# A change to a kernel

A Trainium2 kernel in Tile for eight cores. Each change is traced through the code before it is run; then its result is given, and at the end why.

## The reference

~~~python
import numpy as np
import jax
import jax.numpy as jnp
def _softmax(x, axis=-1):
    return jax.nn.softmax(x, axis=axis)
def _gelu(x):
    return jax.nn.gelu(x, approximate=True)
def _silu(x):
    return jax.nn.silu(x)
def _sigmoid(x):
    return jax.nn.sigmoid(x)
def _layernorm(x, axis=-1, eps=1e-05):
    m = jnp.mean(x, axis=axis, keepdims=True)
    v = jnp.var(x, axis=axis, keepdims=True)
    return (x - m) / jnp.sqrt(v + eps)
def _scatter_add(tgt, idx, src, axis=0):
    return tgt.at[idx].add(src)
def _segment_sum(src, seg, n):
    return jax.ops.segment_sum(src, seg, n)
kernel_name = 'mk_adaln_d1_jaxref_r4_f8030c'
def setup_float32(seed: int=0):
    np.random.seed(seed)
    _w = jnp.asarray
    def _L0_attn_setup():
        import jax, jax.numpy as jnp
        import numpy as np
        BATCH, SEQ, D_MODEL, D_STATE = (4, 1024, 512, 256)
        key = jax.random.key(0)
        kx, kb, kc = jax.random.split(key, 3)
        x = jax.random.normal(kx, (BATCH, SEQ, D_MODEL), dtype=jnp.float32)
        B = jax.random.normal(kb, (D_STATE, D_MODEL), dtype=jnp.float32) * 0.01
        C = jax.random.normal(kc, (D_MODEL, D_STATE), dtype=jnp.float32) * 0.01
        D = jnp.zeros((D_MODEL,), dtype=jnp.float32)
        return {'x': x, 'B': B, 'C': C, 'D': D}
    _L0_attn_in = _L0_attn_setup()
    def _L0_ffn_setup():
        import jax, jax.numpy as jnp
        import numpy as np
        E = 8
        K = 2
        DIM = 512
        INTER = 352
        N_SHARED = 2
        STD = 0.02
        key = jax.random.key(0)
        ks = jax.random.split(key, 9)
        B, S = (2, 512)
        return {'x': jax.random.normal(ks[0], (B, S, DIM), dtype=jnp.float32), 'gate_w': jax.random.normal(ks[1], (E, DIM), dtype=jnp.float32) * STD, 'router_bias': jnp.zeros((E,), dtype=jnp.float32), 'W1': jax.random.normal(ks[2], (E, DIM, INTER), dtype=jnp.float32) * STD, 'W3': jax.random.normal(ks[3], (E, DIM, INTER), dtype=jnp.float32) * STD, 'W2': jax.random.normal(ks[4], (E, INTER, DIM), dtype=jnp.float32) * STD, 'sw1': jax.random.normal(ks[5], (N_SHARED * INTER, DIM), dtype=jnp.float32) * STD, 'sw3': jax.random.normal(ks[6], (N_SHARED * INTER, DIM), dtype=jnp.float32) * STD, 'sw2': jax.random.normal(ks[7], (DIM, N_SHARED * INTER), dtype=jnp.float32) * STD}
    _L0_ffn_in = _L0_ffn_setup()
    _L0_c = _w((lambda *s: np.random.randn(*s).astype(np.float32) * 0.05)(1, 512))
    _L0_wmod = _w((lambda *s: np.random.randn(*s).astype(np.float32) * 0.05)(512, 6 * 512) * 512 ** (-0.5))
    _d = {'L0_attn_x': _L0_attn_in['x'], 'L0_attn_B': _L0_attn_in['B'], 'L0_attn_C': _L0_attn_in['C'], 'L0_attn_D': _L0_attn_in['D'], 'L0_ffn_gate_w': _L0_ffn_in['gate_w'], 'L0_ffn_router_bias': _L0_ffn_in['router_bias'], 'L0_ffn_W1': _L0_ffn_in['W1'], 'L0_ffn_W3': _L0_ffn_in['W3'], 'L0_ffn_W2': _L0_ffn_in['W2'], 'L0_ffn_sw1': _L0_ffn_in['sw1'], 'L0_ffn_sw3': _L0_ffn_in['sw3'], 'L0_ffn_sw2': _L0_ffn_in['sw2'], 'L0_c': _L0_c, 'L0_wmod': _L0_wmod}
    _x0 = _d['L0_attn_x']
    _d['L0_attn_x'] = jax.random.normal(jax.random.fold_in(jax.random.key(0), 1), (1, 2048, 512), dtype=_x0.dtype)
    del _x0
    return _d
def reference_float32(L0_attn_x, L0_attn_B, L0_attn_C, L0_attn_D, L0_ffn_gate_w, L0_ffn_router_bias, L0_ffn_W1, L0_ffn_W3, L0_ffn_W2, L0_ffn_sw1, L0_ffn_sw3, L0_ffn_sw2, L0_c, L0_wmod):
    def _L0_attn_ref(x, B, C, D):
        import jax, jax.numpy as jnp
        import numpy as np
        BATCH, SEQ, D_MODEL, D_STATE = (4, 1024, 512, 256)
        state = jnp.tanh(jnp.einsum('bsd,nd->bsn', x, B))
        return jnp.einsum('bsn,dn->bsd', state, C) + D * x
    def _L0_ffn_ref(x, gate_w, router_bias, W1, W3, W2, sw1, sw3, sw2):
        import jax, jax.numpy as jnp
        import numpy as np
        E = 8
        K = 2
        DIM = 512
        INTER = 352
        N_SHARED = 2
        STD = 0.02
        B, S, D = x.shape
        X = x.reshape(-1, D)
        T = X.shape[0]
        logits = jnp.einsum('td,ed->te', X, gate_w)
        scores = jax.nn.sigmoid(logits)
        sel = scores + router_bias[None, :]
        _, idx = jax.lax.top_k(sel, K)
        w = jnp.take_along_axis(scores, idx, axis=1)
        w = w / jnp.clip(jnp.sum(w, axis=-1, keepdims=True), 1e-12)
        gate_full = jnp.zeros((T, E), dtype=w.dtype).at[jnp.arange(T)[:, None], idx].set(w)
        h1 = jnp.einsum('td,edh->eth', X, W1)
        h3 = jnp.einsum('td,edh->eth', X, W3)
        y = jnp.einsum('eth,ehd->etd', jax.nn.silu(h1) * h3, W2)
        out = jnp.einsum('etd,te->td', y, gate_full)
        shared = jnp.einsum('th,dh->td', jax.nn.silu(jnp.einsum('td,hd->th', X, sw1)) * jnp.einsum('td,hd->th', X, sw3), sw2)
        out = out + shared
        return out.reshape(B, S, D)
    x = L0_attn_x
    mod = (_silu(L0_c) @ L0_wmod).reshape(L0_c.shape[0], 6, 1, -1)
    sa, ca, ga, sb, cb, gb = (mod[:, 0], mod[:, 1], mod[:, 2], mod[:, 3], mod[:, 4], mod[:, 5])
    ga = (2 * (ga >= 0) - 1) * jnp.maximum(jnp.abs(ga), 0.25)
    gb = (2 * (gb >= 0) - 1) * jnp.maximum(jnp.abs(gb), 0.25)
    h = _layernorm(x, axis=-1) * (1 + ca) + sa
    x = x + ga * _L0_attn_ref(h, L0_attn_B, L0_attn_C, L0_attn_D)
    h = _layernorm(x, axis=-1) * (1 + cb) + sb
    x = x + gb * _L0_ffn_ref(h, L0_ffn_gate_w, L0_ffn_router_bias, L0_ffn_W1, L0_ffn_W3, L0_ffn_W2, L0_ffn_sw1, L0_ffn_sw3, L0_ffn_sw2)
    return x
_drawn_inputs = setup_float32
def setup_float32(seed=0):
    import zlib
    import numpy as np
    out = dict(_drawn_inputs(seed))
    spreads = {'L0_attn_D': (0.0, 0.325), 'L0_ffn_router_bias': (0.0, 0.8)}
    factors = {'L0_attn_B': 6.532,
     'L0_attn_C': 6.521,
     'L0_ffn_gate_w': 8.0,
     'L0_ffn_W1': 7.96,
     'L0_ffn_W3': 7.806,
     'L0_ffn_W2': 7.794,
     'L0_ffn_sw1': 3.999,
     'L0_ffn_sw3': 3.911,
     'L0_ffn_sw2': 3.904}
    for name, (base, spread) in spreads.items():
        noise = np.random.default_rng([zlib.crc32(name.encode()), seed]).standard_normal(out[name].shape)
        drawn = base * np.exp(spread * noise) if base else spread * noise
        out[name] = jnp.asarray(drawn.astype(out[name].dtype))
    for name, factor in factors.items():
        out[name] = (out[name] * factor).astype(out[name].dtype)
    return out
def setup_inputs():
    return {k: jnp.asarray(v).astype(jnp.bfloat16) for k, v in setup_float32(0).items()}
def reference(**inputs):
    out = reference_float32(**{k: v.astype(jnp.float32) for k, v in inputs.items()})
    return jax.tree.map(lambda v: v.astype(jnp.bfloat16), out)
~~~

## The kernel

This version passes the check below.

~~~python
from concourse import mybir
import concourse.bass as bass
from concourse.libnrt import PhysicalAddress, get_dma_mask_from_physical, logical_to_physical_core_id
BF = mybir.dt.bfloat16
F32 = mybir.dt.float32
I32 = mybir.dt.int32
ACT = mybir.ActivationFunctionType
ALU = mybir.AluOpType
PE = mybir.EngineType.PE
ENGINES = {PE, mybir.EngineType.Activation, mybir.EngineType.DVE, mybir.EngineType.SP, mybir.EngineType.Pool}
G8 = [list(range(8))]
T = 256
D = 512
E = 8
HID = 352
SH = 704
MO = (0, 128, 224)
def input_shard_spec():
    every = ("core_a", "core_b", "hbm")
    return {"L0_attn_x": (None, every, None), "L0_wmod": (None, every)}
def kernel(tc, ins, outs):
    nc = tc.nc
    v, s, g, pe = nc.vector, nc.scalar, nc.gpsimd, nc.tensor
    out = outs[0]
    with (
        tc.sbuf_pool(name="keep", bufs=1) as K,
        tc.sbuf_pool(name="work", bufs=3) as W,
        tc.psum_pool(name="ps", bufs=1) as PS,
        tc.manual_schedule(engines=ENGINES),
    ):
        banks = [PS.tile([128, 512], F32, name=f"bank{i}") for i in range(8)]
        def f2(i):
            return banks[i][:].rearrange("p (i f) -> p i f", i=2)
        def b4(i):
            return banks[i][:].bitcast(BF).rearrange("p (c f) -> p c f", c=4)
        c_sb = K.tile([128, 4], BF, name="c_sb")
        wm = K.tile([128, 4, 384], BF, name="wm")
        x_sb = K.tile([128, 2, D], BF, name="x_sb")
        b_sb = K.tile([128, 2, D], BF, name="b_sb")
        ct_sb = K.tile([128, 4, 256], BF, name="ct_sb")
        d_row = K.tile([4, 128], BF, name="d_row")
        gw_sb = K.tile([8, D], BF, name="gw_sb")
        rb_bc = K.tile([128, E], BF, name="rb_bc")
        swT = [K.tile([128, 4, SH], BF, name=f"swT{i}") for i in range(2)]
        sw2T = K.tile([128, 6, D], BF, name="sw2T")
        w1 = [K.tile([128, 4, HID], BF, name=f"w1_{e}") for e in range(E)]
        w3 = [K.tile([128, 4, HID], BF, name=f"w3_{e}") for e in range(E)]
        w2 = [K.tile([128, 3, D], BF, name=f"w2_{e}") for e in range(E)]
        ident = K.tile([128, 128], BF, name="ident")
        ones = K.tile([128, 128], BF, name="ones")
        upper = K.tile([128, 128], BF, name="upper")
        iota_r = K.tile([128, 256], BF, name="iota_r")
        mhalf = K.tile([128, 2], F32, name="mhalf")
        warm = K.tile([128, 2], F32, name="warm")
        wsrc = ins["L0_wmod"][:, :].rearrange("(p k) n -> p k n", k=4)
        xsrc = ins["L0_attn_x"][0].rearrange("(a p) d -> p a d", p=128)
        nc.sync.dma_start(out=c_sb[:], in_=ins["L0_c"][0].rearrange("(p k) -> p k", k=4))
        v.memset(warm[:], 0.0)
        s.dma_start(out=wm[:, 0:2], in_=wsrc[:, 0:2])
        s.activation(warm[:, 0:1], warm[:, 1:2], ACT.Sigmoid)
        nc.sync.dma_start(out=wm[:, 2:4], in_=wsrc[:, 2:4])
        s.dma_start(out=x_sb[:, 0], in_=xsrc[:, 0])
        nc.sync.dma_start(out=x_sb[:, 1], in_=xsrc[:, 1])
        nc.sync.dma_start(out=b_sb[:], in_=ins["L0_attn_B"][:, :].rearrange("(a p) d -> p a d", p=128))
        nc.sync.dma_start(out=ct_sb[:], in_=ins["L0_attn_C"][:, :].rearrange("(a p) n -> p a n", p=128))
        nc.sync.dma_start(out=gw_sb[:], in_=ins["L0_ffn_gate_w"][:, :])
        nc.sync.dma_start(out=d_row[:], in_=ins["L0_attn_D"][:].rearrange("(c p) -> c p", p=128))
        nc.sync.dma_start(out=rb_bc[:], in_=ins["L0_ffn_router_bias"][:].unsqueeze(0).to_broadcast([128, E]))
        v.memset(ident[:], 0.0)
        g.affine_select(out=ident[:], in_=ident[:], compare_op=ALU.not_equal, fill=1.0, base=0, pattern=[[-1, 128]], channel_multiplier=1)
        v.memset(ones[:], 1.0)
        v.memset(mhalf[:], -0.5)
        g.affine_select(out=upper[:], in_=ones[:], compare_op=ALU.is_gt, fill=0.0, base=0, pattern=[[1, 128]], channel_multiplier=-1)
        g.iota(iota_r[:], pattern=[[1, 256]], base=1, channel_multiplier=0, allow_small_or_imprecise_dtypes=True)
        hs = K.tile([128, 4, 3], BF, name="hs")
        v.memset(hs[:], 1.0)
        for e in range(E):
            v.memset(w2[e][0:32, 2, :], 0.0)
        hgs = {}
        hgb = [K.tile([128, 4, 256], BF, name=f"hg{i}") for i in range(3)]
        slb = [K.tile([128, 3, 256], BF, name=f"sl{i}") for i in range(2)]
        h3b = [K.tile([128, 3, 256], BF, name=f"h3{i}") for i in range(2)]
        for t in slb + h3b + hgb[:2]:
            g.memset(t[:], 0.0)
        v.memset(hgb[2][:], 0.0)
        def spin(n, bk=7):
            for _ in range(n):
                pe.matmul(banks[bk][:, 0:128], ones[:], ones[:], start=True, stop=True)
        sg = K.tile([128, 4], F32, name="sg")
        scf = K.tile([128, 4], F32, name="scf")
        sc = K.tile([128, 4, 2], BF, name="sc")
        s.activation(sg[:], c_sb[:], ACT.Sigmoid)
        v.tensor_tensor(scf[:], sg[:], c_sb[:], ALU.mult)
        v.tensor_copy(sc[:, :, 0], scf[:])
        v.tensor_tensor(sc[:, :, 1], scf[:], sc[:, :, 0], ALU.subtract)
        def rstd(js, mv, rs):
            v.tensor_scalar(rs, mv[:, js, 1], 1e-5, None, ALU.add)
            g.tensor_tensor(rs, rs, mhalf[:, js], ALU.pow)
        def shift(js, mv, rs, nm):
            v.scalar_tensor_tensor(nm, mv[:, js, 0], -1.0, rs, ALU.mult, ALU.mult)
        def flip(dst_bank, src, quarters):
            for q, (r, c) in enumerate(quarters):
                pe.transpose(banks[dst_bank][:].bitcast(BF)[:, q * 128:(q + 1) * 128], src[:, r, c * 128:(c + 1) * 128], ident[:])
            return banks[dst_bank][:].bitcast(BF)[:, 0:128 * len(quarters)]
        def split(hi, lo, full):
            v.tensor_copy(hi, full)
            v.tensor_tensor(lo, full, hi, ALU.subtract)
        spin(26)
        mp = banks[0][:, 0:6].rearrange("p (q i) -> p q i", i=2)
        for q in range(3):
            for k in range(4):
                pe.matmul(mp[:, q, :], wm[:, k, q * 128:(q + 1) * 128], sc[:, k, :], start=(k == 0), stop=(k == 3))
        mine = K.tile([128, 3], F32, name="mine")
        mods = K.tile([128, 8, 3], F32, name="mods")
        hold = v.tensor_reduce(mine[:], mp[:], mybir.AxisListType.X, ALU.add)
        with tc.collective(replica_groups=G8, shared_outs=[mods[:]], sems=1) as cc:
            (recv,) = cc.sems
            inc = cc.remote_dma_broadcast_einops(mods[:], mine[:], remote_sem=recv, repeat="R p f -> S p R f")
            cc.wait_inc(recv, inc, acquire=[mods[:]])
        def after(dma, inst):
            tc.add_manual_dep(dma.ins, inst.ins.name, mybir.DependencyInfo(mybir.DependencyClass.Sync, mybir.DependencyReason.DATA), reason="the broadcast first")
        def load13(e):
            q = nc.sync.dma_start(out=w1[e][:], in_=ins["L0_ffn_W1"][e].rearrange("(c p) h -> p c h", p=128))
            nc.sync.dma_start(out=w3[e][:], in_=ins["L0_ffn_W3"][e].rearrange("(c p) h -> p c h", p=128))
            return q
        def load2(e):
            nc.sync.dma_start(out=w2[e][:, 0:2, :], in_=ins["L0_ffn_W2"][e, 0:256, :].rearrange("(c p) d -> p c d", p=128))
            nc.sync.dma_start(out=w2[e][32:128, 2, :], in_=ins["L0_ffn_W2"][e, 256:352, :])
        after(load13(0), hold)
        for i, n in enumerate(("L0_ffn_sw1", "L0_ffn_sw3")):
            nc.sync.dma_start_transpose(out=swT[i][:], in_=ins[n][:, :])
        nc.sync.dma_start_transpose(out=sw2T[:, 0:5, :], in_=ins["L0_ffn_sw2"][:, 0:640])
        nc.sync.dma_start_transpose(out=sw2T[:, 5, :], in_=ins["L0_ffn_sw2"][:, 576:704])
        for e in range(1, E):
            load13(e)
        for e in range(4):
            load2(e)
        st1 = K.tile([128, 2, 6], F32, name="st1")
        mv1 = K.tile([128, 2, 2], F32, name="mv1")
        rn = K.tile([128, 2, 2], F32, name="rn")
        rnh = K.tile([128, 2, 2, 2], BF, name="rnh")
        xT = K.tile([128, 2, 4, 128], BF, name="xT")
        bT = K.tile([128, 4, 256], BF, name="bT")
        bcT = K.tile([128, 4, 256], BF, name="bcT")
        cT = K.tile([128, 2, D], BF, name="cT")
        gwT = K.tile([128, 4, E], BF, name="gwT")
        d_f = K.tile([128, 4], F32, name="d_f")
        rn_bc = K.tile([128, 2, T], F32, name="rn_bc")
        GT = K.tile([128, 2, E, 256], BF, name="GT")
        half = GT[:].rearrange("p j e s -> p j (e s)")
        xf = half[:, 0].bitcast(F32).rearrange("p (j d) -> p j d", j=2)
        pr = f2(5)
        for j in range(2):
            v.bn_stats(st1[:, j, :], x_sb[:, j, :])
            s.copy(xT[:, j], flip(3 + j, x_sb, [(j, c) for c in range(4)]).rearrange("p (c t) -> p c t", c=4))
        for j in range(2):
            v.bn_aggr(mv1[:, j, :], st1[:, j, :])
        rstd(slice(0, 2), mv1, rn[:, 0, :])
        spin(4)
        for h in range(2):
            q = flip(1 + h, b_sb, [(a, c) for c in (2 * h, 2 * h + 1) for a in range(2)]).rearrange("p (c n) -> p c n", c=2)
            (s.copy if h else v.tensor_copy)(bT[:, 2 * h:2 * h + 2, :], q)
        pt = banks[0][:, 16:64].bitcast(BF)
        for c in range(4):
            pe.transpose(pt[:, c * E:(c + 1) * E], gw_sb[:, c * 128:(c + 1) * 128], ident[0:8, 0:8])
        pe.transpose(pt[:, 32:36], d_row[:], ident[0:4, 0:4])
        v.tensor_copy(gwT[:], pt[:, 0:32].rearrange("p (c e) -> p c e", c=4))
        v.tensor_copy(d_f[:], pt[:, 32:36])
        def pre(w, first, last):
            for n in range(2):
                for c in (2, 3, 0, 1):
                    pe.matmul(pr[:, n, :].rearrange("p (j t) -> p j t", j=2), w[:, c, n * 128:(n + 1) * 128], xT[:, :, c, :], start=(first and c == 2 and n == 0), stop=(last and c == 1), skip_group_check=True)
        pre(bT, True, False)
        shift(slice(0, 2), mv1, rn[:, 0, :], rn[:, 1, :])
        split(rnh[:, 0], rnh[:, 1], rn[:])
        m6 = mods[:].rearrange("p r f -> p (r f)").rearrange("p (j c) -> p j c", c=4)
        for c in (2, 3, 0, 1):
            if c < 2:
                v.tensor_scalar(bcT[:, c, :], bT[:, c, :], m6[:, 1, c:c + 1], None, ALU.mult)
            else:
                s.activation(bcT[:, c, :], bT[:, c, :], ACT.Copy, scale=m6[:, 1, c:c + 1])
        for i in range(2):
            for j in range(2):
                for h in range(2):
                    pe.matmul(banks[6][:, i * 256 + j * 128:i * 256 + j * 128 + 128], rnh[:, h, i, j:j + 1].to_broadcast([128, 128]), ident[:], start=(h == 0), stop=(h == 1))
        s.copy(rn_bc[:], f2(6))
        pre(bcT, False, True)
        split(hs[:, :, 1], hs[:, :, 2], m6[:, 0, :])
        q3 = banks[0][:, 80:86].rearrange("p (n k) -> p n k", n=2)
        gv = K.tile([128, 6, 4], F32, name="gv")
        gh = K.tile([128, 2, 6, 4], BF, name="gh")
        sgn = K.tile([128, 2, 4], F32, name="sgn")
        dc = K.tile([128, 4], F32, name="dc")
        qr = K.tile([128, 2, 2], F32, name="qr")
        top_ = K.tile([128, 2, 4], F32, name="top_")
        g.tensor_scalar(top_[:], m6[:, 2::3, :], 0.25, None, ALU.max)
        g.tensor_scalar(gv[:, 0:2, :], m6[:, 2::3, :], -0.25, None, ALU.min)
        g.tensor_scalar(sgn[:], m6[:, 2::3, :], 0.0, None, ALU.is_ge)
        g.tensor_tensor(top_[:], top_[:], gv[:, 0:2, :], ALU.subtract)
        g.tensor_scalar(dc[:], m6[:, 1, :], 1.0, None, ALU.add)
        g.tensor_tensor(top_[:], top_[:], sgn[:], ALU.mult)
        g.tensor_tensor(dc[:], dc[:], d_f[:], ALU.mult)
        g.tensor_tensor(gv[:, 0:2, :], gv[:, 0:2, :], top_[:], ALU.add)
        g.tensor_tensor(gv[:, 3, :], d_f[:], m6[:, 0, :], ALU.mult)
        g.tensor_tensor(gv[:, 2, :], dc[:], gv[:, 0, :], ALU.mult)
        g.tensor_copy(gh[:, 0, 0:4], gv[:, 0:4])
        g.tensor_tensor(gh[:, 1, 0:4], gv[:, 0:4], gh[:, 0, 0:4], ALU.subtract)
        one_c = gv[:, 4, :]
        gmf = K.tile([128, 4, E], F32, name="gmf")
        gm = K.tile([128, 2, 4, E], BF, name="gm")
        sbp = gh[:, :, 5, :]
        g.tensor_scalar(one_c, m6[:, 4, :], 1.0, None, ALU.add)
        g.tensor_tensor(gmf[:], gwT[:], one_c.unsqueeze(2).to_broadcast([128, 4, E]), ALU.mult)
        for hi, lo, full in ((gm[:, 0], gm[:, 1], gmf[:]), (gh[:, 0, 5, :], gh[:, 1, 5, :], m6[:, 3, :]), (gh[:, 0, 4, :], gh[:, 1, 4, :], one_c)):
            g.tensor_copy(hi, full)
            g.tensor_tensor(lo, full, hi, ALU.subtract)
        uf = K.tile([128, 2, T], F32, name="uf")
        stf = uf
        shi = K.tile([128, 2, T], BF, name="shi")
        slo = K.tile([128, 2, T], BF, name="slo")
        g_bc = K.tile([128, 3, D], F32, name="g_bc")
        wx = xf
        def spread(i, bk, evict=True, to=None):
            for c in range(4):
                for h in range(2):
                    pe.matmul(banks[bk][:, c * 128:(c + 1) * 128], gh[:, h, i, c:c + 1].to_broadcast([128, 128]), ident[:], start=(h == 0 and (evict or c == 0)), stop=(h == 1 and evict), skip_group_check=not evict)
            if evict:
                s.copy(g_bc[:, i, :] if to is None else to, banks[bk][:])
        def hat(j):
            s.activation(xf[:, j, :], x_sb[:, j, :], ACT.Identity, bias=rn[:, 1, j:j + 1], scale=rn[:, 0, j:j + 1])
        def flip_c(n):
            q = flip(3 + n, ct_sb, [(a, n) for a in range(4)])
            s.copy(cT[:, n, :], q)
        hat(0)
        for n in range(2):
            flip_c(n)
        for n in range(2):
            for c in range(4):
                pe.matmul(q3[:, n, :], bT[:, c, n * 128:(n + 1) * 128], hs[:, c, :], start=(n == 0 and c == 0), stop=False, skip_group_check=True)
            for c in range(4):
                pe.matmul(q3[:, n, 0:1], bcT[:, c, n * 128:(n + 1) * 128], hs[:, c, 0:1], start=False, stop=(c == 3), skip_group_check=True)
        spread(2, 1)
        for n in range(2):
            v.tensor_tensor(uf[:, n, :], pr[:, n, :], rn_bc[:, 0, :], ALU.mult)
        v.tensor_copy(qr[:, :, 0], q3[:, :, 0])
        v.tensor_reduce(qr[:, :, 1], q3[:, :, 1:3], mybir.AxisListType.X, ALU.add)
        for n in range(2):
            v.scalar_tensor_tensor(uf[:, n, :], rn_bc[:, 1, :], qr[:, n, 0:1], uf[:, n, :], ALU.mult, ALU.add)
        for n in range(2):
            s.activation(stf[:, n, :], uf[:, n, :], ACT.Tanh, bias=qr[:, n, 1:2])
            v.tensor_copy(shi[:, n, :], stf[:, n, :])
        spread(3, 6, False)
        spread(0, 2)
        hat(1)
        for n in range(2):
            v.tensor_tensor(slo[:, n, :], stf[:, n, :], shi[:, n, :], ALU.subtract)
        g.tensor_tensor(wx[:, 0, :], xf[:, 0, :], g_bc[:, 2, :], ALU.mult)
        g.tensor_tensor(wx[:, 0, :], wx[:, 0, :], x_sb[:, 0, :], ALU.add)
        g.tensor_tensor(wx[:, 1, :], xf[:, 1, :], g_bc[:, 2, :], ALU.mult)
        g.tensor_tensor(wx[:, 1, :], wx[:, 1, :], x_sb[:, 1, :], ALU.add)
        for j in range(2):
            if j:
                spread(3, 7, False)
            for i, st in enumerate((shi, slo)):
                for n in range(2):
                    pe.matmul(banks[6 + j][:], st[:, n, j * 128:(j + 1) * 128], cT[:, n, :], start=False, stop=(i == 1 and n == 1), skip_group_check=True)
        x1 = K.tile([128, 2, D], F32, name="x1")
        x1hi = xT[:].rearrange("p j c t -> p j (c t)")
        x1lo = bT[:].rearrange("p (j c) t -> p j (c t)", j=2)
        x1T = half[:, 1].rearrange("p (i c t) -> p i c t", i=2, c=4)
        x2 = bcT[:].rearrange("p (j c) t -> p j (c t)", j=2)
        st2 = K.tile([128, 2, 6], F32, name="st2")
        mv2 = K.tile([128, 2, 2], F32, name="mv2")
        rs2 = K.tile([128, 2], F32, name="rs2")
        nm2 = K.tile([128, 2], F32, name="nm2")
        lg = banks[0][:, 64:80].rearrange("p (j e) -> p j e", j=2)
        lq = banks[0][:, 88:104].rearrange("p (j e) -> p j e", j=2)
        for c in range(4):
            for h in range(2):
                pe.matmul(lq[:, 0, :], ones[:], gm[:, h, c, :], start=(c == 0 and h == 0), stop=(c == 3 and h == 1), skip_group_check=True)
        for c in range(4):
            for h in range(2):
                pe.matmul(lq[:, 1, :], sbp[:, h, c:c + 1].to_broadcast([128, 128]), gwT[:, c, :], start=False, stop=(c == 3 and h == 1), skip_group_check=True)
        qs = K.tile([128, 2, E], F32, name="qs")
        la = K.tile([128, 2, E], F32, name="la")
        def scaled(j):
            v.tensor_tensor(x1[:, j, :], banks[6 + j][:], g_bc[:, 0, :], ALU.mult)
        def added(j):
            v.tensor_tensor(x1[:, j, :], x1[:, j, :], wx[:, j, :], ALU.add)
            s.copy(x1hi[:, j, :], x1[:, j, :])
        def moments(j):
            v.bn_aggr(mv2[:, j, :], st2[:, j, :])
            rstd(slice(j, j + 1), mv2, rs2[:, j:j + 1])
        def low(j):
            g.tensor_tensor(x1lo[:, j, :], x1[:, j, :], x1hi[:, j, :], ALU.subtract)
        def high(j):
            v.tensor_scalar(x2[:, j, :], x1[:, j, :], mv2[:, j, 0:1], rs2[:, j:j + 1], ALU.subtract, ALU.mult)
        def flip_x1(i, src_, j, bk):
            q = flip(bk, src_, [(j, c) for c in range(4)]).rearrange("p (c t) -> p c t", c=4)
            (v.tensor_copy if (i, j) == (1, 1) else s.copy)(x1T[:, i, :, j * 128:(j + 1) * 128], q)
        def logits(i, h):
            for j in range(2):
                for c in range(4):
                    pe.matmul(lg[:, j, :], x1T[:, i, c, j * 128:(j + 1) * 128], gm[:, h, c, :], start=(i == 0 and h == 0 and j == 0 and c == 0), stop=(i == 1 and c == 3), skip_group_check=True)
        h2T = K.tile([128, 4, T], BF, name="h2T")
        def out2(j):
            tj = slice(j * 128, (j + 1) * 128)
            qs_ = [flip(5 + h, x2, [(j, 2 * h), (j, 2 * h + 1)]).rearrange("p (c t) -> p c t", c=2) for h in range(2)]
            for c in range(4):
                if c < 2:
                    v.tensor_scalar(h2T[:, c, tj], qs_[0][:, c, :], one_c[:, c:c + 1], m6[:, 3, c:c + 1], ALU.mult, ALU.add)
                else:
                    s.activation(h2T[:, c, tj], qs_[1][:, c - 2, :], ACT.Identity, bias=m6[:, 3, c:c + 1], scale=one_c[:, c:c + 1])
        bcs = [t[:].rearrange("p a f -> p (a f)").bitcast(F32) for t in (b_sb, ct_sb)]
        h2 = K.tile([128, 2, D], BF, name="h2")
        h2f = uf[:].rearrange("p n t -> p (n t)")
        def rows(j):
            g.tensor_tensor(h2f, x2[:, j, :], bcs[0], ALU.mult)
            g.tensor_tensor(h2[:, j, :], h2f, bcs[1], ALU.add)
        scaled(0)
        spread(4, 2, to=bcs[0])
        spread(5, 3, to=bcs[1])
        added(0)
        v.bn_stats(st2[:, 0, :], x1[:, 0, :])
        moments(0)
        spread(1, 2)
        spin(8, 4)
        flip_x1(0, x1hi, 0, 1)
        scaled(1)
        high(0)
        added(1)
        low(0)
        spin(6, 4)
        out2(0)
        v.bn_stats(st2[:, 1, :], x1[:, 1, :])
        moments(1)
        low(1)
        v.tensor_copy(qs[:], lq)
        flip_x1(0, x1hi, 1, 3)
        flip_x1(1, x1lo, 0, 7)
        high(1)
        rows(0)
        rows(1)
        ss = K.tile([128, 6, T], BF, name="ss")
        sls = {}
        UP = (2, 3, 4, 5, 6, 1)
        SO = (0, 128, 256, 384, 512, 576)
        def up(a, js=None):
            p = f2(UP[a])
            for j in ((0, 1) if js is None else js):
                tj = slice(0, T) if js is None else slice(j * 128, (j + 1) * 128)
                for i in range(2):
                    for c in range(4):
                        pe.matmul(p[:, i, tj], swT[i][:, c, SO[a]:SO[a] + 128], h2T[:, c, tj], start=(c == 0 and (js is None or (j == 0 and i == 0))), stop=(c == 3), skip_group_check=js is not None)
                if js is None:
                    break
        def up_silu(a):
            sls[a] = W.tile([128, T], BF, name="sl")
            s.activation(sls[a][:], f2(UP[a])[:, 0, :], ACT.Silu)
        def up_mul(a):
            v.tensor_tensor(ss[:, a, :], sls.pop(a)[:], f2(UP[a])[:, 1, :], ALU.mult)
        scores = K.tile([128, 2, E], F32, name="scores")
        for a in (0, 1, 2, 5):
            up(a, (0,))
        logits(0, 0)
        logits(0, 1)
        out2(1)
        flip_x1(1, x1lo, 1, 7)
        for j in range(2):
            shift(slice(j, j + 1), mv2, rs2[:, j:j + 1], nm2[:, j:j + 1])
        for j in range(2):
            v.scalar_tensor_tensor(la[:, j, :], qs[:, 0, :], nm2[:, j:j + 1], qs[:, 1, :], ALU.mult, ALU.add)
        up(0, (1,))
        logits(1, 0)
        up(1, (1,))
        up(2, (1,))
        up(5, (1,))
        for j in range(2):
            v.scalar_tensor_tensor(la[:, j, :], lg[:, j, :], rs2[:, j:j + 1], la[:, j, :], ALU.mult, ALU.add)
        s.activation(scores[:], la[:], ACT.Sigmoid)
        s.activation(warm[:, 0:1], scores[:, 0, 0:1], ACT.Silu)
        sel = K.tile([128, 2, E], F32, name="sel")
        top = K.tile([128, 2, 8], F32, name="top")
        mask = K.tile([128, 2, E], F32, name="mask")
        maskb = K.tile([128, 2, E], BF, name="maskb")
        gates = K.tile([128, 2, E], F32, name="gates")
        den = K.tile([128, 2], F32, name="den")
        posm = K.tile([128, 2, E], F32, name="posm")
        v.tensor_tensor(sel[:], scores[:], rb_bc[:].unsqueeze(1).to_broadcast([128, 2, E]), ALU.add)
        for j in range(2):
            v.max(top[:, j, :], sel[:, j, :])
        for j in range(2):
            v.tensor_scalar(mask[:, j, :], sel[:, j, :], top[:, j, 1:2], None, ALU.is_ge)
        v.tensor_copy(maskb[:], mask[:])
        up(3)
        p = banks[0][:, 96:112].rearrange("p (j e) -> p j e", j=2)
        pc = banks[0][:, 128:136]
        for j in range(2):
            pe.matmul(pc, ones[:], maskb[:, j, :], start=(j == 0), stop=(j == 1))
        pe.matmul(p[:, 0, :], upper[:], maskb[:, 0, :], start=True, stop=True)
        pe.matmul(p[:, 1, :], ones[:], maskb[:, 0, :], start=True, stop=False)
        pe.matmul(p[:, 1, :], upper[:], maskb[:, 1, :], start=False, stop=True)
        up(4)
        counts = K.tile([1, 3 * E + 3], I32, name="counts")
        cnt = counts[:, 0:3 * E].rearrange("o (a e) -> o a e", e=E)
        for i, k in enumerate((1, 256, 2)):
            v.memset(counts[:, 3 * E + i:3 * E + i + 1], k)
        cntf = K.tile([1, 2, E], F32, name="cntf")
        v.tensor_scalar(cnt[:, 0, :], pc[0:1, :], 1.0, None, ALU.max)
        v.scalar_tensor_tensor(posm[:], p, 1.0, mask[:], ALU.add, ALU.mult)
        for i, lim in enumerate((0.0, 128.0)):
            v.tensor_scalar(cntf[:, i, :], pc[0:1, :], lim, 255.0, ALU.is_gt, ALU.mult)
        v.tensor_scalar(cnt[:, 1:3, :], cntf[:], 1.0, None, ALU.add)
        PT = K.tile([128, 2, E, 256], BF, name="PT")
        def onehot(e):
            for j in range(2):
                v.tensor_scalar(PT[:, j, e, :], iota_r[:], posm[:, j, e:e + 1], None, ALU.is_equal)
        def gated(e):
            for j in range(2):
                v.tensor_scalar(GT[:, j, e, :], iota_r[:], posm[:, j, e:e + 1], gates[:, j, e:e + 1], ALU.is_equal, ALU.mult)
        onehot(0)
        onehot(1)
        for a in range(3):
            up_silu(a)
            up_mul(a)
        v.tensor_tensor(gates[:], scores[:], mask[:], ALU.mult)
        v.tensor_reduce(den[:], gates[:], mybir.AxisListType.X, ALU.add)
        onehot(2)
        v.tensor_scalar(den[:], den[:], 1e-12, None, ALU.max)
        v.reciprocal(den[:], den[:])
        up_silu(3)
        up_mul(3)
        for j in range(2):
            v.tensor_scalar(gates[:, j, :], gates[:, j, :], den[:, j:j + 1], None, ALU.mult)
        ACTE = mybir.EngineType.Activation
        _, regs = nc.values_load_multi_w_load_instructions(
            counts[:], engines=(PE, ACTE), min_val=1, max_val=256,
            skip_runtime_bounds_check_because="clamped to 1..256 on the Vector engine: a count of 256 tokens, or 1 / 256")
        n_sh, y_sh, a_sh, a_y = {}, ({}, {}), {}, {}
        def extent(to, e, i):
            to[e] = pe.shape_register(i * E + e)
            pe.move_shape([to[e]], [[(regs[3 * E], regs[i * E + e])]])
        def extent_act(e):
            a_sh[e] = s.shape_register(e), s.shape_register(E + e)
            one, n = regs[3 * E], regs[e]
            s.move_shape([a_sh[e][0]], [[(one, n)]])
            s.move_shape([a_sh[e][1]], [[(regs[3 * E + 1], regs[3 * E + 2]), (one, n)]])
            a_y[e] = s.shape_register(2 * E + e)
            s.move_shape([a_y[e]], [[(one, regs[2 * E + e])]])
        ring = {"l": [2, 3, 4, 5, 6], "n": 0}
        def nb():
            b = ring["l"][ring["n"] % len(ring["l"])]
            ring["n"] += 1
            return b
        def acc(dh, t):
            return f2(7)[:, t, :] if dh == 0 else f2(t)[:, 0, :]
        def shared2(dh):
            for a in range(6):
                lo = 0 if a < 5 else 64
                for t in range(2):
                    pe.matmul(acc(dh, t), ss[lo:128, a, t * 128:(t + 1) * 128], sw2T[lo:128, a, dh * 256:dh * 256 + 256], start=(a == 0 and (dh == 1 or t == 0)), stop=False, skip_group_check=True)
        S = K.tile([128, 2, E, 2, 128], BF, name="S")
        se = [K.tile([128, 3, 256], BF, name=f"se{e}")[:] for e in range(E)]
        def gather(e):
            extent(n_sh, e, 0)
            extent_act(e)
            hg = hgs[e] = hgb[e % 3]
            for c2 in range(2):
                p = f2(nb())
                for i in range(2):
                    c = 2 * c2 + i
                    for j in range(2):
                        pe.matmul(p[:, i, :].shape_from_register(n_sh[e]), h2[:, j, c * 128:(c + 1) * 128], PT[:, j, e, :].shape_from_register(n_sh[e]), start=(j == 0), stop=(j == 1))
                s.activation(hg[:, 2 * c2:2 * c2 + 2, :].shape_from_register(a_sh[e][1]), p.shape_from_register(a_sh[e][1]), ACT.Copy)
        def expand(e):
            hg = hgs[e]
            for j in range(2):
                extent(y_sh[j], e, 1 + j)
            sl, h3 = slb[e % 2], h3b[e % 2]
            for m in range(3):
                p = f2(nb())
                for i, w in enumerate((w1, w3)):
                    for c in range(4):
                        pe.matmul(p[:, i, :].shape_from_register(n_sh[e]), w[e][:, c, MO[m]:MO[m] + 128], hg[:, c, :].shape_from_register(n_sh[e]), start=(c == 0), stop=(c == 3))
                s.activation(sl[:, m, :].shape_from_register(a_sh[e][0]), p[:, 0, :].shape_from_register(a_sh[e][0]), ACT.Silu)
                s.activation(h3[:, m, :].shape_from_register(a_sh[e][0]), p[:, 1, :].shape_from_register(a_sh[e][0]), ACT.Copy)
        gather(0)
        onehot(3)
        up_silu(4)
        up_mul(4)
        gather(1)
        up_silu(5)
        up_mul(5)
        onehot(4)
        for e in range(4):
            gated(e)
        for e in range(E):
            expand(e)
            if e + 2 < E:
                gather(e + 2)
            v.tensor_tensor(se[e], slb[e % 2][:], h3b[e % 2][:], ALU.mult)
            if e + 5 < E:
                onehot(e + 5)
            if e < 2:
                gated(4 + 2 * e)
                gated(5 + 2 * e)
            if e == 2:
                for j in range(2):
                    nc.sync.dma_start_transpose(out=S[:, j].rearrange("p e k t -> p (e k) t"), in_=GT[:, j].rearrange("p e s -> p (e s)"))
                for e2 in range(4, E):
                    load2(e2)
            if e == 4:
                shared2(0)
            if e == 5:
                shared2(1)
        ys = {}
        def contract(dh, e):
            ds = slice(dh * 256, dh * 256 + 256)
            y = ys[dh, e] = W.tile([128, 2, 256], BF, name="y", bufs=10)
            p = f2(nb())
            for j in range(2):
                for k in range(3):
                    pe.matmul(p[:, j, :].shape_from_register(y_sh[j][e]), se[e][:, k, j * 128:(j + 1) * 128], w2[e][:, k, ds].shape_from_register(y_sh[j][e]), start=(k == 0), stop=(k == 2))
            (v.tensor_copy if e % 2 else s.copy)(y[:, 0, :], p[:, 0, :])
            s.activation(y[:, 1, :].shape_from_register(a_y[e]), p[:, 1, :].shape_from_register(a_y[e]), ACT.Copy)
        def combine(dh, e, ts):
            y = ys[dh, e]
            for j in range(2):
                for t in ts:
                    pe.matmul(acc(dh, t).shape_from_register(y_sh[j][e]), S[:, t, e, j, :], y[:, j, :].shape_from_register(y_sh[j][e]), start=False, stop=(e == 7 and j == 1), skip_group_check=True)
        fin = [K.tile([128, 2, 256], BF, name=f"fin{dh}") for dh in range(2)]
        every = [K.tile([128, 7, 2, 256], BF, name=f"every{dh}") for dh in range(2)]
        def finish(dh, ts):
            ds = slice(dh * 256, dh * 256 + 256)
            tmp = [W.tile([128, 256], F32, name="tmp", bufs=2) for _ in ts]
            for i, t in enumerate(ts):
                v.tensor_tensor(tmp[i][:], acc(dh, t), g_bc[:, 1, ds], ALU.mult)
            for i, t in enumerate(ts):
                (v if i == len(ts) - 1 else g).tensor_tensor(fin[dh][:, t, :], tmp[i][:], x1[:, t, ds], ALU.add)
        def send(k, dh, t0, t1):
            ds = slice(dh * 256, dh * 256 + 256)
            rows = out[0, :, ds].rearrange("(r t p) d -> p r t d", r=8, p=128)
            got, mine_ = every[dh], fin[dh]
            for arm in tc.SwitchCoreId([mybir.EngineType.Pool, mybir.EngineType.SP]):
                rank = arm.logical % 8
                phys = [logical_to_physical_core_id(arm.logical - rank + r, arm.node_id_4, trn_type="TRN2") for r in range(8)]
                lanes = [get_dma_mask_from_physical(p, phys[0]) for p in phys]
                if rank:
                    to = PhysicalAddress.from_phys(phys[0], node_id=arm.node_id_4)
                    cc.remote_dma(got[:, rank - 1, t0:t1].rearrange("p t f -> p (t f)"), mine_[:, t0:t1].rearrange("p t f -> p (t f)"), remote_sem=cc.sems[k], pid=to.pnc, routing_id=to.rid, dma_engine_mask=lanes[rank])
                else:
                    if k == 0:
                        cc.wait_entry_barrier(synchronizes=[t[:] for t in every])
                    nc.sync.dma_start(out=rows[:, 0, t0:t1], in_=mine_[:, t0:t1])
                    cc.wait_inc(cc.sems[k], sum(m.bit_count() for m in lanes[1:]), acquire=[got[:, :, t0:t1]])
                    for t in range(t0, t1):
                        nc.sync.dma_start(out=rows[:, 1:8, t], in_=got[:, :, t])
        cc_cm = tc.collective(replica_groups=G8, shared_outs=[t[:] for t in every], sems=3)
        cc = cc_cm.__enter__()
        steps = [(dh, e) for dh in range(2) for e in range(E)]
        AHEAD = 2
        for st in steps[:AHEAD]:
            contract(*st)
        for i, st in enumerate(steps):
            if i + AHEAD < len(steps):
                contract(*steps[i + AHEAD])
            combine(*st, (0,) if st[0] else (0, 1))
            if st == (0, E - 1):
                finish(0, (0, 1))
                send(0, 0, 0, 2)
        finish(1, (0,))
        send(1, 1, 0, 1)
        for e in range(E):
            combine(1, e, (1,))
        finish(1, (1,))
        send(2, 1, 1, 2)
        cc_cm.__exit__(None, None, None)
~~~

## The check

Each version is built for the chip and then run in the instruction-level simulator with its race detector on. The run must end, and the outputs must be finite and agree with the reference within bounds. A version can fail by a data race, a semaphore race, a deadlock, NaN or inf, wrong values, a read of memory that it has not written, or a refusal by the build. The simulator fills memory that was never written with NaN and refuses most reads of bytes that still belong to an earlier tile. Tile gives a tile its slot at its first write; tiles of one tag take their slots in the order in which the code first writes them, while other ready work may be reordered; a deadlock over slots is found when the kernel is built.

## Change 1, to the kernel above

~~~diff
--- before.py
+++ after.py
@@ -231,15 +231,14 @@
         def flip_c(n):
             q = flip(3 + n, ct_sb, [(a, n) for a in range(4)])
             s.copy(cT[:, n, :], q)
-        hat(0)
-        for n in range(2):
-            flip_c(n)
         for n in range(2):
             for c in range(4):
                 pe.matmul(q3[:, n, :], bT[:, c, n * 128:(n + 1) * 128], hs[:, c, :], start=(n == 0 and c == 0), stop=False, skip_group_check=True)
             for c in range(4):
                 pe.matmul(q3[:, n, 0:1], bcT[:, c, n * 128:(n + 1) * 128], hs[:, c, 0:1], start=False, stop=(c == 3), skip_group_check=True)
-        spread(2, 1)
+        hat(0)
+        for n in range(2):
+            flip_c(n)
         for n in range(2):
             v.tensor_tensor(uf[:, n, :], pr[:, n, :], rn_bc[:, 0, :], ALU.mult)
         v.tensor_copy(qr[:, :, 0], q3[:, :, 0])
@@ -249,6 +248,7 @@
         for n in range(2):
             s.activation(stf[:, n, :], uf[:, n, :], ACT.Tanh, bias=qr[:, n, 1:2])
             v.tensor_copy(shi[:, n, :], stf[:, n, :])
+        spread(2, 1)
         spread(3, 6, False)
         spread(0, 2)
         hat(1)
@@ -328,13 +328,14 @@
         flip_x1(0, x1hi, 0, 1)
         scaled(1)
         high(0)
-        added(1)
+        v.tensor_tensor(x1[:, 1, :], x1[:, 1, :], wx[:, 1, :], ALU.add)
         low(0)
-        spin(6, 4)
-        out2(0)
         v.bn_stats(st2[:, 1, :], x1[:, 1, :])
         moments(1)
         low(1)
+        spin(6, 4)
+        out2(0)
+        s.copy(x1hi[:, 1, :], x1[:, 1, :])
         v.tensor_copy(qs[:], lq)
         flip_x1(0, x1hi, 1, 3)
         flip_x1(1, x1lo, 0, 7)
@@ -392,7 +393,6 @@
         for j in range(2):
             v.tensor_scalar(mask[:, j, :], sel[:, j, :], top[:, j, 1:2], None, ALU.is_ge)
         v.tensor_copy(maskb[:], mask[:])
-        up(3)
         p = banks[0][:, 96:112].rearrange("p (j e) -> p j e", j=2)
         pc = banks[0][:, 128:136]
         for j in range(2):
@@ -400,6 +400,7 @@
         pe.matmul(p[:, 0, :], upper[:], maskb[:, 0, :], start=True, stop=True)
         pe.matmul(p[:, 1, :], ones[:], maskb[:, 0, :], start=True, stop=False)
         pe.matmul(p[:, 1, :], upper[:], maskb[:, 1, :], start=False, stop=True)
+        up(3)
         up(4)
         counts = K.tile([1, 3 * E + 3], I32, name="counts")
         cnt = counts[:, 0:3 * E].rearrange("o (a e) -> o a e", e=E)
@@ -417,21 +418,16 @@
                 v.tensor_scalar(PT[:, j, e, :], iota_r[:], posm[:, j, e:e + 1], None, ALU.is_equal)
         def gated(e):
             for j in range(2):
-                v.tensor_scalar(GT[:, j, e, :], iota_r[:], posm[:, j, e:e + 1], gates[:, j, e:e + 1], ALU.is_equal, ALU.mult)
-        onehot(0)
-        onehot(1)
+                (g if e < 4 else v).tensor_scalar(GT[:, j, e, :], iota_r[:], posm[:, j, e:e + 1], gates[:, j, e:e + 1], ALU.is_equal, ALU.mult)
         for a in range(3):
             up_silu(a)
-            up_mul(a)
-        v.tensor_tensor(gates[:], scores[:], mask[:], ALU.mult)
-        v.tensor_reduce(den[:], gates[:], mybir.AxisListType.X, ALU.add)
-        onehot(2)
-        v.tensor_scalar(den[:], den[:], 1e-12, None, ALU.max)
-        v.reciprocal(den[:], den[:])
-        up_silu(3)
-        up_mul(3)
-        for j in range(2):
-            v.tensor_scalar(gates[:, j, :], gates[:, j, :], den[:, j:j + 1], None, ALU.mult)
+        up_silu(5)
+        onehot(0)
+        up_mul(0)
+        up_mul(1)
+        onehot(1)
+        up_mul(2)
+        up_mul(5)
         ACTE = mybir.EngineType.Activation
         _, regs = nc.values_load_multi_w_load_instructions(
             counts[:], engines=(PE, ACTE), min_val=1, max_val=256,
@@ -456,6 +452,9 @@
             return f2(7)[:, t, :] if dh == 0 else f2(t)[:, 0, :]
         def shared2(dh):
             for a in range(6):
+                for k in range(2):
+                    if 12 * dh + 2 * a + k < 2 * E:
+                        extent(y_sh[k], 6 * dh + a, 1 + k)
                 lo = 0 if a < 5 else 64
                 for t in range(2):
                     pe.matmul(acc(dh, t), ss[lo:128, a, t * 128:(t + 1) * 128], sw2T[lo:128, a, dh * 256:dh * 256 + 256], start=(a == 0 and (dh == 1 or t == 0)), stop=False, skip_group_check=True)
@@ -474,8 +473,6 @@
                 s.activation(hg[:, 2 * c2:2 * c2 + 2, :].shape_from_register(a_sh[e][1]), p.shape_from_register(a_sh[e][1]), ACT.Copy)
         def expand(e):
             hg = hgs[e]
-            for j in range(2):
-                extent(y_sh[j], e, 1 + j)
             sl, h3 = slb[e % 2], h3b[e % 2]
             for m in range(3):
                 p = f2(nb())
@@ -485,12 +482,19 @@
                 s.activation(sl[:, m, :].shape_from_register(a_sh[e][0]), p[:, 0, :].shape_from_register(a_sh[e][0]), ACT.Silu)
                 s.activation(h3[:, m, :].shape_from_register(a_sh[e][0]), p[:, 1, :].shape_from_register(a_sh[e][0]), ACT.Copy)
         gather(0)
-        onehot(3)
+        up_silu(3)
+        up_mul(3)
+        onehot(2)
+        gather(1)
         up_silu(4)
         up_mul(4)
-        gather(1)
-        up_silu(5)
-        up_mul(5)
+        v.tensor_tensor(gates[:], scores[:], mask[:], ALU.mult)
+        v.tensor_reduce(den[:], gates[:], mybir.AxisListType.X, ALU.add)
+        onehot(3)
+        v.tensor_scalar(den[:], den[:], 1e-12, None, ALU.max)
+        v.reciprocal(den[:], den[:])
+        for j in range(2):
+            v.tensor_scalar(gates[:, j, :], gates[:, j, :], den[:, j:j + 1], None, ALU.mult)
         onehot(4)
         for e in range(4):
             gated(e)
~~~

### Trace

1. The hunks in order.
 - (a) The `q3` matmuls (bank 0, columns 80:86) move ahead of `hat(0)` and `flip_c` (banks 3, 4). `spread(2, 1)` (bank 1, `g_bc[:, 2]`) moves after the Tanh loop.
 - (b) `added(1)` is split. Its DVE add stays, and its `s.copy(x1hi[:, 1, :], ...)` moves below `low(1)`, `spin` and `out2(0)`. `bn_stats`, `moments(1)` and `low(1)` move up.
 - (c) `up(3)` (bank 5) moves after the count and prefix matmuls in bank 0.
 - (d) `gated(e)` for e < 4 goes to the Pool engine.
 - (e) `up_silu`, `up_mul`, `onehot` and the gates are reordered (tag `sl`, 3 slots; banks 1 to 6).
 - (f) The `extent(y_sh[...])` calls move from `expand` to `shared2`.
 - (g) `gather(1)`, `up_silu(3)`, the gates and `onehot(2)`, `onehot(3)` are reordered.

2. Hunk (a), bank 0. Does the moved `start=(n == 0 and c == 0)` spoil an open group? It clears the bits of bank 0 only. The earlier users, `mp` and `pt`, are finished groups, and their data was consumed by `v.tensor_reduce(mine...)`, `gwT` and `d_f`; clearing bits keeps data. `lq` and `lg` start later. Between the old and new positions nothing else writes bank 0. The inputs `hs`, `bT` and `bcT` are written above, and none of them depends on `hat(0)` or `cT`. Closed.

3. Hunk (a), `g_bc[:, 2]`. Its readers are the `g.tensor_tensor(wx[:, 0, :], xf[:, 0, :], g_bc[:, 2, :], ...)` lines, still below `spread(2, 1)`. ACT order becomes `hat(0)`, two `cT` copies, two Tanh, `g_bc[2]`, `g_bc[0]`, `hat(1)`. Tanh needs `uf` and `qr` from DVE, which need `pr`, `rn_bc` and `q3`, none from a later ACT line. Bank 1 was last read by the `bT` copy. No cycle and no stale read.

4. Hunk (b), the operands of `low`. The body is `g.tensor_tensor(x1lo[:, j, :], x1[:, j, :], x1hi[:, j, :], ALU.subtract)`. For j = 0, `added(0)` has already run `s.copy(x1hi[:, 0, :], x1[:, 0, :])`, so that call is sound. For j = 1 the new order is: add into `x1[:, 1]`, `low(0)`, `bn_stats`, `moments(1)`, `low(1)`, `spin(6, 4)`, `out2(0)`, and only then `s.copy(x1hi[:, 1, :], x1[:, 1, :])`. Who writes `x1hi[:, 1]` before `low(1)`?

5. `x1hi = xT[:].rearrange("p j c t -> p j (c t)")` is a view of `xT`. The only earlier writer of that half is the start-up line `s.copy(xT[:, j], flip(3 + j, x_sb, ...))` with j = 1. So at `low(1)` the bytes are the transposed raw input: initialised and finite, in the same tile. Neither the NaN fill nor the earlier-tile refusal applies. The dependency tracker sees a read of the start-up write, then a later ACT write that must wait for the Pool read. That is an ordered write-after-read, not a race, and it freezes the wrong order into the program.

6. What follows: `x1lo[:, 1]` becomes `x1 - xT_old` in place of the rounding remainder `x1 - bf16(x1)`. `flip_x1(1, x1lo, 1, 7)` transposes it into `x1T[:, 1, :, 128:256]`, and `logits(1, 0)` adds its product with `gm[:, 0]` onto `lg[:, 1, :]`, whose i = 0 part comes from the correct `x1hi` (its flip follows the copy). The sum is about `gm` times `(2*x1 - xT_old)`, where `xT_old` even has channel on the partition and token on the free axis. An error of order one per element takes the place of one of order 2^-9.

7. Could later arithmetic hide it? `la[:, 1]` takes `lg[:, 1]` times `rs2`, then the Sigmoid gives `scores`, and `v.max` with `mask` picks two experts. `gate_w` has spread 0.02 × 8 = 0.16 over 512 terms, so logits have a spread near 3.6 and the error is of that size. Many tokens 128 to 255 of every core choose other experts, and all get other gates. The expert weights have spread about 0.16, so the pre-activations are again of order 3 to 4 and the routed contribution is not small beside the residual; `gb` is at least 0.25 in magnitude. The values stay finite: `posm` is a one-based rank with bounded counts and `den` is clamped at 1e-12. This is a large finite error on every schedule.

8. The rest of hunk (b). The moved ACT copy waits for `low(1)` on Pool, which waits for the DVE add of `x1[:, 1]`. `out2(0)` needs `x2[:, 0]` from `high(0)`, above it. No cycle arises.

9. Hunk (c). `pc` and `p` in bank 0 need `maskb`, written above; `up(3)` needs `h2T` and bank 5, last read by `out2(1)`. Only PE order changes.

10. Hunk (e), tag `sl`: first writes run 0, 1, 2, 5, 3, 4 over three slots. Does `up_silu(5)`, ahead of `up_mul(0)` in the code, lock up? It waits on ACT for slot 0, released by `up_mul(0)` on DVE. DVE reaches that after `posm` and `onehot(0)`, which need PE's count matmuls and no later ACT line. Then `up_mul(5)` waits for `up_silu(5)`. `up_silu(3)` takes the slot of 1, and `up_silu(4)` that of 2. No cycle.

11. Hunk (g), banks: `gather(0)` takes 2 and 3, read by `up_mul(0)` and `up_mul(1)`. `gather(1)` takes 4 and 5, read by `up_mul(2)` and `up_mul(3)`, both earlier in code. `expand(0)` starts at bank 6 after `up_mul(4)`. Bank 1 is free after `up_mul(5)`. The one-hot for each expert precedes its gather: `onehot(1)` before `gather(1)`, `onehot(2)` before `gather(2)` in trip e = 0, `onehot(5)` in trip 0 before `gather(5)` in trip 3. `gates` is scaled before `gated(0)`.

12. Hunk (f): dh = 0 gives e = 0..5 for k = 0 and 1; dh = 1 passes `12 + 2a + k < 16` for a = 0, 1, giving e = 6, 7. All 16 `y_sh` entries exist before the first `contract`, since `shared2(1)` runs at e = 5.

13. Hunk (d): operands are `iota_r`, `posm`, `gates` and `GT`, all SBUF, so the Trainium skill's bar on GpSimd touching PSUM is respected. Pool already runs `tensor_scalar` with a comparison here; the Trainium skill does not say whether two pointer scalars are refused on Pool. `GT` overlays `wx` and `x1T`, whose readers are recorded on the same tile.

14. Weighing: steps 4 to 7 give a certain, ordered read of the previous contents of `x1hi[:, 1]`. It is finite and wrong, and reaches the routing of half the tokens. The one lesser doubt is the Pool form in step 13. The forecast is that the run ends and the outputs disagree with the reference.

Verdict before the run: it gives wrong values (chance of passing: 3 in 100).

### Result

The version gave wrong values.

~~~text
AssertionError: relative error 4.382253e-01 > 2e-2
assert 0.4382253406424345 < 0.02
~~~

## Trying a fix

Steps 4 to 7 found this fault: `low(1)` precedes the copy into `x1hi[:, 1, :]`, and the wrong logits account for the relative error 4.382253e-01 against 2e-2. A repair must put that copy first; moving `low(1)` below it keeps the delayed copy and early moments.

~~~diff
--- before.py
+++ after.py
@@ -333,8 +333,8 @@
         v.bn_stats(st2[:, 1, :], x1[:, 1, :])
         moments(1)
-        low(1)
         spin(6, 4)
         out2(0)
         s.copy(x1hi[:, 1, :], x1[:, 1, :])
+        low(1)
         v.tensor_copy(qs[:], lq)
         flip_x1(0, x1hi, 1, 3)
~~~

`low(1)` now subtracts the fresh bf16 copy, so `x1lo[:, 1]` is the rounding remainder again, before `flip_x1(1, x1lo, 1, 7)` reads it. On Pool it waits for the ACT copy, behind `out2(0)`, which needs `high(0)` and an earlier Pool `pow`; no cycle forms. The reordered gates, `sl` slots and `GT` writes on Pool might hide a second fault in the values, but their orders hold in the code. Chance of passing: 93 in 100.

The patched version passed the check.

The run confirms that placing `low(1)` before the copy was the fault and that the patch cures it; the patched version was not run on a chip. It gives up the early place of `low(1)`, which on Pool now also waits for ACT to pass `out2(0)`. Moving the copy above `low(1)` would serve too, but takes back the delayed copy. The other hunks passed only together; no run tested one alone.

## Why change 1 failed

The deciding rule is from the code: a subtraction reads whatever the last earlier write in program order left. Tracking orders accesses, but does not know which value was meant. Before the change `added(1)` held both the DVE add and the ACT copy and stood above `low(1)`, so the remainder was always taken against the fresh copy. A chip would be harmed too, since the emitted order itself is wrong.

The trace in hindsight. The forecast was right. Steps 4 and 5 decided it, by finding that the only earlier writer of `x1hi[:, 1]` is the start-up `xT` copy; steps 6 and 7 carried it to the gates.

Step 11's bank numbers hold on recount: `UP = (2, 3, 4, 5, 6, 1)` and the ring give `gather(1)` banks 4 and 5, and `up_mul(2)` and `up_mul(3)` both precede it.

The patched version keeps the Pool form of `gated` that step 13 left open, so the build and simulator accept it; the chip's behaviour was not run. Step 7's estimate of the size rested on rough spreads, and the measured error agrees with it only in being large.

To carry over. When a fused helper is split and its halves are moved apart, check that each reader of the moved write still follows it, especially where the destination is a view of an older, already written tile, because stale finite bytes raise no memory error.
